# A change to a kernel

A Trainium2 kernel in raw Bass. Each change is traced through the code before it is run; then its result is given, and at the end why.

## The inputs

From the reference program:

~~~python
kernel_name = 'mk_xattn_ffn_d1_seqx_r2_16bc8c'
~~~

The reference program's inputs, by name, type and shape:

~~~text
x: float32 [4, 1024, 1024]
ctx_2048: float32 [4, 1024, 1024]
L0_ffn_pweight: float32 [1024, 1024, 4]
L0_ffn_nweight: float32 [1024, 1024, 4]
L0_ffn_exps: float32 [4]
L0_ffn_bexps: float32 [4]
L0_ffn_mask_weight: float32 [4]
L0_ffn_scale: float32 [1]
L0_ffn_pbias: float32 [1024, 4]
L0_ffn_nbias: float32 [1024, 4]
L0_ffn_biasscale: float32 [1]
~~~

## The kernel

This version passes the check below. Parts that the changes do not touch are left out, as marked.

~~~python
import math
from contextlib import ExitStack
import concourse.bass as bass
from concourse import mybir
ALU = mybir.AluOpType
ACT = mybir.ActivationFunctionType
AX_X = mybir.AxisListType.X
F32 = mybir.dt.float32
F16 = mybir.dt.float16
BF16 = mybir.dt.bfloat16
P = 128
B, SEQ, DM = 4, 1024, 1024
NT = SEQ // P
TILES = B * NT
H, D = 16, 64
KT_N = DM // P
NBITS = 4
EPS = 1e-5
SCALE = D ** -0.5
P_SCALE = 1024.0
MASKED = -1e30
ROUND = 1.5 * 2 ** 23
GROUP = 4
GROUPS = H // GROUP
HPJ = [4, 4, 2, 2, 1, 1, 1, 1]
HEAD_STRIDE = [128, 256, 512, 512, 1024, 1024, 1024, 1024]
V_PLACES, K_PLACES = 10, 9
WCH = 256
NWCH = DM // WCH
CHUNKS = 32
PAIRS = 4
class Job:
    def __init__(self, n, t, q, chunk0):
        self.n, self.t, self.q = n, t, q
        self.i = t % NT
        self.heads = HPJ[self.i]
        self.head0 = q * self.heads
        self.keys = (self.i + 1) * P
        self.par = n % 2
        blocks = self.heads * (self.i + 1)
        count = -(-blocks // 4)
        size = -(-blocks // count)
        self.chunks = [(chunk0 + c, range(size * c, min(size * c + size, blocks))) for c in range(count)]
        self.group = GROUPS * t + self.head0 // GROUP
        self.opens_group = self.head0 % GROUP == 0
        self.closes_group = (self.head0 + self.heads) % GROUP == 0
JOBS, FIRST = [], []
# ... lines 48 to 52 left out
LAST_OF_GROUP = [j.n for j in JOBS if j.closes_group]
def steps(t):
    return FIRST[t + 1] - FIRST[t]
def batch_end(t):
    return FIRST[(t // NT + 1) * NT]
def linear_plan(t):
    n = steps(t) if t < TILES else 0
    if t < 5:
        return []
    if t < 8:
        return [(t - 5, 0, n)]
    if t == 8:
        return [(3, 0, n // 2), (4, n // 2, n // 2)]
    return [(t - 4, 0, n)]
def y_plan(t):
    if t < 4 or t >= TILES:
        return []
    if t < 7:
        return [t - 4]
    if t == 7:
        return [3, 4]
    return [t - 3] + ([t - 2] if t == TILES - 1 else [])
TAIL = TILES - 4
MATMULS = 2 * 3 * KT_N
def matmuls_at(t, s):
    out = []
    for k, s0, n in linear_plan(t):
        if s0 <= s < s0 + n:
            out.append((k, MATMULS * (s - s0) // n, MATMULS * (s - s0 + 1) // n))
    return out
Y_HI, Y_LO = {4: 0, 8: 0, 16: 0}, {4: 1, 8: 2, 16: 2}
C_HI, C_LO = {4: 1, 8: 2, 16: 4}, {4: 2, 8: 4, 16: 6}
Q_STEPS = {4: (0, 1, 2, 3), 8: (1, 2, 4, 6), 16: (3, 5, 8, 11)}
BIAS = {4: 2, 8: 4, 16: 9}
Y_LATE = {0: (10, 12, 14), 4: (12, 13, 14), TILES - 3: (12, 13, 14)}
def q_at(t, s, part):
    if t + 2 >= TILES:
        return False
    late = {5: (6, 7, 9, 11), 6: (6, 7, 9, 11), 7: (6, 7, 9, 11), 8: (1, 2, 3, 3)}
    return s == late.get(t, Q_STEPS[steps(t)])[part]
def y_begun(t, s):
    late = [k for k in late_in(t) if Y_LATE[k][0] == s]
    return late + ([k for k in y_plan(t + 1) if k not in Y_LATE] if s == steps(t) - 1 else [])
def late_in(t):
    return [k for k in y_plan(t) if k in Y_LATE]
def y_at(t, s, part):
    return [k for k in y_plan(t)
            if s == (Y_LATE[k][part] if k in Y_LATE else (Y_HI, Y_LO)[part - 1][steps(t)])]
def weight_step(t, s):
    if t > 4 or (t == 4 and s >= CHUNKS + 2 - 24):
        return None
    return (0, 4, 8, 16, 24)[t] + s
def reached(eng, s, value):
    if value > 0:
        eng.wait_ge(s, value)
def build(nc, x, ctx_in, pweight, nweight, exps, bexps, mask_weight, scale, pbias, nbias, biasscale, out):
# ... lines 109 to 113 left out
    with ExitStack() as stack:
        def sb(name, shape, dt):
            return stack.enter_context(nc.sbuf_tensor(name, shape, dt))
        def sem(name):
            return stack.enter_context(nc.semaphore(name))
        wt = sb("wt", [P, 2, KT_N, DM], F16)
        v16 = sb("v16", [P, V_PLACES, H, 2 * D], F16)
        kt16 = sb("kt16", [P, K_PLACES, H, P], F16)
        ring = sb("ring", [P, NT, DM], F32)
        cin = sb("cin", [P, DM], F32)
        norm32 = sb("norm32", [P, DM], F32)
# ... lines 125 to 132 left out
        y16 = sb("y16", [P, 2, KT_N, P], F16)
        yt = sb("yt", [P, 2, 2 * KT_N, P], F16)
        bias_row = sb("bias_row", [P, DM], F32)
        id32 = sb("id32", [P, P], F32)
# ... lines 137 to 146 left out
        bvec = sb("bvec", [P, 8], F32)
        def as_f32(m, place):
            return m[:, place].rearrange("p h c -> p (h c)").bitcast(F32)
        pairs = [(as_f32(v16, 8), as_f32(v16, 9)), (as_f32(v16, 7), as_f32(kt16, 8)),
                 (as_f32(kt16, 7), as_f32(kt16, 6)), (as_f32(yt, 0), as_f32(yt, 1))]
        w32 = ring[:, 7, :]
        ones32 = y16[:, 0, 0:2, :].bitcast(F32).rearrange("p a b -> p (a b)")
        bits = y16[:, 1, 0, :].bitcast(F32).rearrange("p (a n) -> p a n", a=2)
        bdiag = norm32[:, :].rearrange("p (j q) -> p j q", j=8)
        coef = small[:, 14:18]
        slot = stack.enter_context(nc.psum_tensor("slot", [P, 2, 1024], F32))
        ptb = stack.enter_context(nc.psum_tensor("ptb", [P, 2, 512], F32))
        oacc = stack.enter_context(nc.psum_tensor("oacc", [P, GROUP, 2 * D], F32))
        ffnb = stack.enter_context(nc.psum_tensor("ffnb", [P, 512], F32))
# ... lines 161 to 164 left out
        k_in = [sem(f"k_in{r}") for r in range(2)]
        y_in = [sem(f"y_in{r}") for r in range(2)]
        w_in = [sem(f"w_in{r}") for r in range(PAIRS)]
        wt_in = sem("wt_in")
        out_done = [sem(f"out_done{r}") for r in range(4)]
        small_in = sem("small_in")
        s_done, mx_ready, p_done = sem("s_done"), sem("mx_ready"), sem("p_done")
# ... lines 172 to 175 left out
        y_stats, y_mv, y_rs, y_norm, y_hi, y_lo = (sem("y_" + n) for n in ("stats", "mv", "rs", "norm", "hi", "lo"))
        c_hi, c_lo = sem("c_hi"), sem("c_lo")
        bias_added, ffn_done, res_done = sem("bias_added"), sem("ffn_done"), sem("res_done")
        th_ready, d_ready, w_mul, w_sum, w_hi, w_lo = (
            sem("w_" + n) for n in ("tanh", "diff", "mul", "sum", "hi", "lo"))
        pool_const, coef_tanh, coef_step, bias_step = (
            sem(n) for n in ("pool_const", "coef_tanh", "coef_step", "bias_step"))
        bias_summed, bias_out = sem("bias_summed"), sem("bias_out")
        block = stack.enter_context(nc.Block())
        @block.sync
        def _(sp):
            def load_x(t):
                if t >= NT:
                    sp.wait_ge(out_done[(t - NT) % 4], 16 * ((t - NT) // 4 + 1))
                elif t == 7:
                    sp.wait_ge(w_lo, KT_N)
                sp.dma_start(ring[:, t % NT, :], x_t[t]).then_inc(x_in[t % 4], 16)
            def load_c(t):
                reached(sp, c_lo, t)
                sp.dma_start(cin[:, :], c_t[t]).then_inc(c_in, 16)
            def load_w(w):
                reached(sp, w_sum, w - PAIRS + 1)
                sp.dma_start(pairs[w % PAIRS][0], pw_t[w // NWCH, w % NWCH]).then_inc(w_in[w % PAIRS], 16)
                sp.dma_start(pairs[w % PAIRS][1], nw_t[w // NWCH, w % NWCH]).then_inc(w_in[w % PAIRS], 16)
            def turn_k(t):
                sp.wait_ge(c_lo, t + 1)
                if t >= K_PLACES:
                    sp.wait_ge(s_done, batch_end(t - K_PLACES))
                elif t >= 6:
                    sp.wait_ge(w_sum, CHUNKS)
                sp.dma_start_transpose(kt16[:, t % K_PLACES], v16[:, t % V_PLACES]).then_inc(k_in[t % 2], 16)
            def turn_q(t):
                sp.wait_ge(q_lo, t + 1)
                if t >= 2:
                    sp.wait_ge(s_done, FIRST[t - 1])
                sp.dma_start_transpose(qt[:, t % 2], q16[:, :, :]).then_inc(q_in[t % 2], 16)
            def swap_q(t):
                sp.wait_ge(q_in[t % 2], 16 * (t // 2 + 1))
                sp.dma_start(qs[0:D, t % 2], qt[D:P, t % 2]).then_inc(qs_in[t % 2], 16)
                sp.dma_start(qs[D:P, t % 2], qt[0:D, t % 2]).then_inc(qs_in[t % 2], 16)
            def turn_y(k):
                sp.wait_ge(y_lo, k + 1)
                if k < 2:
                    sp.wait_ge(w_sum, CHUNKS)
                else:
                    sp.wait_ge(ffn_done, 2 * (k - 2) + 2)
                sp.dma_start_transpose(yt[:, k % 2], y16[:, :, :, :].rearrange("p a k c -> p (a k) c")
                                       ).then_inc(y_in[k % 2], 16)
            def turn_w(o):
                sp.wait_ge(w_lo, o + 1)
                dst = wt[:, :, :, o * P:(o + 1) * P].rearrange("p a k c -> p (a k) c")
                sp.dma_start_transpose(dst, y16[:, :, :, :].rearrange("p a k c -> p (a k) c")).then_inc(wt_in, 16)
            def store(k):
                sp.wait_ge(res_done, 2 * k + 2)
                sp.dma_start(out_t[k], ring[:, k % NT, :]).then_inc(out_done[k % 4], 16)
            for at, src in ((0, exps), (4, bexps), (8, mask_weight), (12, scale), (13, biasscale)):
                n = src.shape[0]
                sp.dma_start(small[:, at:at + n], src.rearrange("(a n) -> a n", a=1).to_broadcast([P, n])
                             ).then_inc(small_in, 16)
            for k, src in enumerate((pbias, nbias)):
                sp.dma_start(bits[:, k, :], src.rearrange("(p j) n -> p (j n)", p=P)).then_inc(small_in, 16)
            load_x(0)
            load_c(0)
            load_x(1)
            load_w(0)
            load_x(2)
            load_w(1)
            turn_k(0)
            load_c(1)
            turn_q(0)
            swap_q(0)
            load_w(2)
            turn_k(1)
            load_c(2)
            turn_q(1)
            load_w(3)
            for t in range(TILES):
                n = steps(t)
                for s in range(n):
                    if s == 0:
                        if t >= 6:
                            for k, _, _ in linear_plan(t - 1)[-1:]:
                                store(k)
                        if t + 1 < TILES:
                            swap_q(t + 1)
                        if t == 8:
                            turn_y(4)
                    if s == (0 if 4 < t < 9 else n // 2):
                        ahead = {5: 7, 6: 8, 7: 9, 8: 10}.get(t, t + 3)
                        if t != 4 and ahead < TILES:
                            load_x(ahead)
                    if t == 8 and s == 3:
                        store(3)
                        load_x(11)
                    w = weight_step(t, s)
                    if w is not None:
                        if w >= 1 and w + 3 < CHUNKS:
                            load_w(w + 3)
                        if w >= 5 and w % NWCH == 1:
                            turn_w((w - 5) // NWCH)
                    if s == C_LO[n] and t + 3 < TILES:
                        load_c(t + 3)
                    for k in y_at(t, s, 2):
                        if k not in (4, TILES - 3):
                            turn_y(k)
                    if s == n - 1 and t + 2 < TILES:
                        turn_k(t + 2)
                        turn_q(t + 2)
            turn_y(TILES - 3)
# ... lines 285 to 288 left out
            for r in range(4):
                sp.wait_ge(out_done[r], 16 * TILES // 4)
        @block.tensor
        def _(pe):
            def scores(j):
                i, t = j.i, j.t
                if j.n == 0:
                    pe.wait_ge(bias_out, 2)
                reached(pe, p_done, j.n - 1)
                if j.q == 0:
                    pe.wait_ge(qs_in[t % 2], 32 * (t // 2 + 1))
                    pe.wait_ge(k_in[t % 2], 16 * (t // 2 + 1))
                place0 = t - i
                for hh in range(j.heads):
                    h, base = j.head0 + hh, hh * HEAD_STRIDE[i]
                    first = 0
                    while first <= i:
                        place = (place0 + first) % K_PLACES
                        end = min(i + 1, first // 4 * 4 + 4, first + K_PLACES - place)
                        dst = slot[:, j.par, base + first * P:base + end * P]
                        keys = kt16[:, place:place + end - first, h, :]
                        pe.matmul(dst, qt[:, t % 2, h, :], keys, start=True, stop=False, skip_group_check=True)
                        last = pe.matmul(dst, qs[:, t % 2, h, :], keys, start=False, stop=end <= i,
                                         skip_group_check=True)
                        first = end
                    last = pe.matmul(slot[:, j.par, base + i * P:base + (i + 1) * P], idb[:, :], maskb[:, :],
                                     start=False, stop=True, skip_group_check=True)
                last.then_inc(s_done, 1)
            def transpose_p(j):
                pe.wait_ge(p_done, j.n + 1)
                for c, blocks in j.chunks:
                    reached(pe, lo_done, c - 1)
                    for at, k in enumerate(blocks):
                        last = pe.transpose(ptb[:, c % 2, at * P:(at + 1) * P], p32[:, j.par, k * P:(k + 1) * P],
                                            id32[:, :])
                    last.then_inc(t_done, 1)
            def values(j):
                if j.opens_group:
                    reached(pe, osb_done, j.group)
                pe.wait_ge(lo_done, j.chunks[-1][0] + 1)
                for hh in range(j.heads):
                    h = j.head0 + hh
                    for blk in range(j.i + 1):
                        k = hh * (j.i + 1) + blk
                        cols = slice(k * P, (k + 1) * P)
                        v = v16[:, (j.t - j.i + blk) % V_PLACES, h]
                        pe.matmul(oacc[:, h % GROUP, :], pt_hi[:, j.par, cols], v,
                                  start=blk == 0, stop=False, skip_group_check=True)
                        last = pe.matmul(oacc[:, h % GROUP, 0:D], pt_lo[:, j.par, cols], v[:, 0:D],
                                         start=False, stop=blk == j.i, skip_group_check=True)
                last.then_inc(pv_done, 1)
            def linear(k, m0, m1, spare=None):
                for m in range(m0, m1):
                    half, r = divmod(m, 3 * KT_N)
                    term, kk = divmod(r, KT_N)
                    a, c = ((0, 0), (1, 0), (0, 1))[term]
                    if m == 0:
                        pe.wait_ge(y_in[k % 2], 16 * (k // 2 + 1))
                        if k == 0:
                            pe.wait_ge(wt_in, 16 * KT_N)
                    dst = ffnb[:, :] if spare is None or half == 0 else spare
                    if r == 0 and (spare is None or k > TAIL or half == 0):
                        reached(pe, res_done, 2 * k + half - (k > TAIL))
                    last = pe.matmul(dst, yt[:, k % 2, a * KT_N + kk, :], wt[:, c, kk, half * 512:half * 512 + 512],
                                     start=r == 0, stop=r == 3 * KT_N - 1)
                    if r == 3 * KT_N - 1:
                        last.then_inc(ffn_done, 1)
            pe.wait_ge(pool_const, 9)
            pe.wait_ge(bias_step, 18)
            for j in range(8):
                last = pe.matmul(slot[:, 0, j * P:(j + 1) * P], ones32[:, :], bdiag[:, j, :], start=True, stop=True)
            last.then_inc(bias_summed, 1)
            scores(JOBS[0])
            scores(JOBS[1])
            for j in JOBS:
                if j.n + 2 < len(JOBS):
                    scores(JOBS[j.n + 2])
                if j.n > 1:
                    values(JOBS[j.n - 2])
                transpose_p(j)
                for k, m0, m1 in matmuls_at(j.t, j.q):
                    linear(k, m0, m1)
            values(JOBS[-2])
            values(JOBS[-1])
            pe.wait_ge(p_done, len(JOBS))
            for k in range(TAIL, TILES):
                linear(k, 0, MATMULS, slot[:, 0, 0:512])
        @block.scalar
        def _(act):
            def exponentials(j):
                act.wait_ge(mx_ready, j.n + 1)
                for hh in range(j.heads):
                    base = hh * HEAD_STRIDE[j.i]
                    last = nc.scalar.activation(
                        p32[:, j.par, hh * j.keys:(hh + 1) * j.keys], slot[:, j.par, base:base + j.keys],
                        ACT.Exp, bias=mx[:, j.par, hh:hh + 1], scale=1.0,
                        accum_out=rowsum[:, j.t % 2, j.head0 + hh:j.head0 + hh + 1])
                last.then_inc(p_done, 1)
            def high_parts(j):
                reached(act, pv_done, j.n - 1)
                for c, blocks in j.chunks:
                    act.wait_ge(t_done, c + 1)
                    nc.scalar.activation(pt_hi[:, j.par, P * blocks.start:P * blocks.stop],
                                         ptb[:, c % 2, 0:P * len(blocks)], ACT.Copy, scale=P_SCALE
                                         ).then_inc(hi_done, 1)
            def output(g):
                act.wait_ge(pv_done, LAST_OF_GROUP[g] + 1)
                reached(act, osb_added, g - 1)
                nc.scalar.activation(osb[:, g % 2], oacc[:, :, :], ACT.Copy, scale=1.0 / P_SCALE
                                     ).then_inc(osb_done, 1)
            def q_split(t):
                act.wait_ge(q_norm, t + 1)
                if t > 0:
                    act.wait_ge(q_in[(t - 1) % 2], 16 * ((t - 1) // 2 + 1))
                nc.scalar.copy(q16[:, :, 0:D], norm32[:, :].rearrange("p (h d) -> p h d", d=D)).then_inc(q_hi, 1)
            def c_split(t):
                act.wait_ge(c_in, 16 * (t + 1))
                if t >= V_PLACES:
                    act.wait_ge(pv_done, batch_end(t - V_PLACES))
                elif t >= 7:
                    act.wait_ge(w_sum, CHUNKS)
                nc.scalar.copy(v16[:, t % V_PLACES, :, 0:D], cin[:, :].rearrange("p (h d) -> p h d", d=D)
                               ).then_inc(c_hi, 1)
            def y_split(k):
                act.wait_ge(y_norm, k + 1)
                if k == 0:
                    act.wait_ge(wt_in, 16 * KT_N)
                else:
                    act.wait_ge(y_in[(k - 1) % 2], 16 * ((k - 1) // 2 + 1))
                nc.scalar.copy(y16[:, 0, :, :], norm32[:, :].rearrange("p (k c) -> p k c", c=P)).then_inc(y_hi, 1)
            def weights_high(o):
                act.wait_ge(w_sum, NWCH * (o + 1))
                reached(act, wt_in, 16 * o)
                nc.scalar.copy(y16[:, 0, :, :], w32.rearrange("p (k c) -> p k c", c=P)).then_inc(w_hi, 1)
            def chunk_tanh(w):
                act.wait_ge(w_in[w % PAIRS], 32 * (w // PAIRS + 1))
                for half in pairs[w % PAIRS]:
                    last = nc.scalar.activation(half, half, ACT.Tanh, scale=0.5)
                last.then_inc(th_ready, 1)
            def weights(w):
                if w >= 5 and w % NWCH == 1:
                    weights_high((w - 5) // NWCH)
                if w < CHUNKS:
                    chunk_tanh(w)
            act.wait_ge(small_in, 16 * 7)
            nc.scalar.activation(coef, small[:, 8:12], ACT.Tanh, scale=0.5).then_inc(coef_tanh, 1)
            act.wait_ge(bias_summed, 1)
            nc.scalar.copy(bias_row[:, :].rearrange("p (q j) -> p j q", j=8)[:, 0:4, :],
                           slot[:, 0, 0:512].rearrange("p (j q) -> p j q", j=4)).then_inc(bias_out, 1)
            c_split(0)
            q_split(0)
            c_split(1)
            q_split(1)
            exponentials(JOBS[0])
            exponentials(JOBS[1])
            for j in JOBS:
                t, s = j.t, j.q
                if j.n > 1 and JOBS[j.n - 2].closes_group:
                    output(JOBS[j.n - 2].group)
                high_parts(j)
                if j.n + 2 < len(JOBS):
                    exponentials(JOBS[j.n + 2])
                w = weight_step(t, s)
                if w is not None:
                    weights(w)
                for k in y_at(t, s, 1):
                    y_split(k)
                if s == C_HI[steps(t)] and t + 2 < TILES:
# ... lines 457 to 463 left out
        def _(dve):
            def maxima(j):
                dve.wait_ge(s_done, j.n + 1)
                src = slot[:, j.par, :].rearrange("p (h c) -> p h c", c=HEAD_STRIDE[j.i])
                nc.vector.tensor_reduce(mx[:, j.par, 0:j.heads], src[:, 0:j.heads, 0:j.keys], AX_X, ALU.max,
                                        negate=True).then_inc(mx_ready, 1)
            def low_parts(j):
                for c, blocks in j.chunks:
                    dve.wait_ge(hi_done, c + 1)
                    cols = slice(P * blocks.start, P * blocks.stop)
                    nc.vector.scalar_tensor_tensor(pt_lo[:, j.par, cols], ptb[:, c % 2, 0:P * len(blocks)], P_SCALE,
                                                   pt_hi[:, j.par, cols], ALU.mult, ALU.subtract
                                                   ).then_inc(lo_done, 1)
            def reciprocals(g):
                dve.wait_ge(p_done, LAST_OF_GROUP[g] + 1)
                reached(dve, att_ready, g - 1)
                h0 = GROUP * (g % GROUPS)
                nc.vector.reciprocal(rinv[:, g % 2, :], rowsum[:, g // GROUPS % 2, h0:h0 + GROUP]
                                     ).then_inc(rinv_ready, 1)
# ... lines 483 to 489 left out
            def q_moments(t):
                dve.wait_ge(x_in[t % 4], 16 * (t // 4 + 1))
                moments(0, t, ring[:, t % NT, :], q_stats, q_mv, q_rs)
            def y_moments(k):
                dve.wait_ge(x1_ready, GROUPS * (k + 1))
                moments(1, k, ring[:, k % NT, :], y_stats, y_mv, y_rs)
            def q_split(t):
                dve.wait_ge(q_hi, t + 1)
                nc.vector.tensor_tensor(q16[:, :, D:2 * D], norm32[:, :].rearrange("p (h d) -> p h d", d=D),
                                        q16[:, :, 0:D], ALU.subtract).then_inc(q_lo, 1)
            def c_split(t):
                dve.wait_ge(c_hi, t + 1)
                v = v16[:, t % V_PLACES]
                nc.vector.tensor_tensor(v[:, :, D:2 * D], cin[:, :].rearrange("p (h d) -> p h d", d=D),
                                        v[:, :, 0:D], ALU.subtract).then_inc(c_lo, 1)
            def y_split(k):
                dve.wait_ge(y_hi, k + 1)
                nc.vector.tensor_tensor(y16[:, 1, :, :], norm32[:, :].rearrange("p (k c) -> p k c", c=P),
                                        y16[:, 0, :, :], ALU.subtract).then_inc(y_lo, 1)
            def result(k, half, spare=None):
                if half == 0:
                    dve.wait_ge(bias_added, k + 1)
                dve.wait_ge(ffn_done, 2 * k + half + 1)
                cols = ring[:, k % NT, 512 * half:512 * half + 512]
                src = ffnb[:, :] if spare is None or half == 0 else spare
                nc.vector.tensor_tensor(cols, src, cols, ALU.add).then_inc(res_done, 1)
            def weights_sum(w):
                a = pairs[w % PAIRS][0].rearrange("p (k n) -> p k n", n=NBITS)
                dve.wait_ge(d_ready, w + 1)
                nc.vector.tensor_tensor(a, a, coef.unsqueeze(1).to_broadcast([P, WCH, NBITS]), ALU.mult
                                        ).then_inc(w_mul, 1)
                reached(dve, w_lo, w // NWCH)
                dve.wait_ge(w_mul, w + 1)
                nc.vector.tensor_reduce(w32[:, w % NWCH * WCH:(w % NWCH + 1) * WCH], a, AX_X, ALU.add
                                        ).then_inc(w_sum, 1)
            def weights_low(o):
                dve.wait_ge(w_hi, o + 1)
                nc.vector.tensor_tensor(y16[:, 1, :, :], w32.rearrange("p (k c) -> p k c", c=P), y16[:, 0, :, :],
                                        ALU.subtract).then_inc(w_lo, 1)
            def weights(w):
                if w >= 5 and w % NWCH == 1:
                    weights_low((w - 5) // NWCH)
                if 1 <= w <= CHUNKS:
                    weights_sum(w - 1)
            links = [0]
            def bias_link(ins):
                links[0] += 1
                ins.then_inc(bias_step, 1)
                dve.wait_ge(bias_step, links[0])
            dve.wait_ge(coef_tanh, 1)
            bias_link(nc.vector.tensor_scalar(coef, coef, 0.5, 0.5, ALU.mult, ALU.add))
            bias_link(nc.vector.tensor_tensor(coef, coef, small[:, 0:4], ALU.mult))
            bias_link(nc.vector.tensor_scalar(coef, coef, small[:, 12:13], 0.5, ALU.mult, ALU.mult))
            bias_link(nc.vector.tensor_tensor(bits[:, 0, :], bits[:, 0, :], bits[:, 1, :], ALU.subtract))
            bit = bits[:, 0, :].rearrange("p (j n) -> p j n", n=NBITS)
            bias_link(nc.vector.tensor_scalar(bvec[:, :], bit[:, :, 0], small[:, 4:5], None, ALU.mult))
            for n in range(1, NBITS):
# ... lines 547 to 551 left out
            bias_link(nc.vector.tensor_scalar(bvec[:, :], bvec[:, :], ROUND, 1.0 / levels, ALU.subtract, ALU.mult))
            bias_link(nc.vector.tensor_scalar(bvec[:, :], bvec[:, :], small[:, 13:14], None, ALU.mult))
            assert links[0] == 12
            dve.wait_ge(pool_const, 9)
            for j in range(8):
                ins = nc.vector.tensor_scalar(bdiag[:, j, :], id32[:, :], bvec[:, j:j + 1], None, ALU.mult)
                if j >= 2:
                    ins.then_inc(bias_step, 1)
            dve.wait_ge(bias_summed, 1)
            nc.vector.tensor_copy(bias_row[:, :].rearrange("p (q j) -> p j q", j=8)[:, 4:8, :],
                                  slot[:, 0, 512:1024].rearrange("p (j q) -> p j q", j=4)).then_inc(bias_out, 1)
            q_moments(0)
            c_split(0)
            q_split(0)
            q_moments(1)
            c_split(1)
            q_split(1)
            maxima(JOBS[0])
            maxima(JOBS[1])
            for j in JOBS:
                t, s = j.t, j.q
                if j.n + 2 < len(JOBS):
                    maxima(JOBS[j.n + 2])
                if j.n > 1 and JOBS[j.n - 2].closes_group:
                    reciprocals(JOBS[j.n - 2].group)
                low_parts(j)
                w = weight_step(t, s)
                if w is not None:
                    weights(w)
                for k in y_at(t, s, 2):
                    y_split(k)
                if s == C_LO[steps(t)] and t + 2 < TILES:
# ... lines 584 to 603 left out
        def _(pool):
# ... lines 605 to 617 left out
            def q_prepare(t, y_before):
                deviation(0, t, q_mv, q_rs, 1.0 / SCALE ** 2)
                reached(pool, q_lo, t)
                reached(pool, y_lo, y_before)
                normalise(0, ring[:, t % NT, :], q_norm)
# ... lines 623 to 631 left out
            def add_attention(g):
                pool.wait_ge(osb_done, g + 1)
                reached(pool, x1_ready, g)
                o = osb[:, g % 2]
                nc.gpsimd.tensor_tensor(att[:, :, :], o[:, :, 0:D], o[:, :, D:2 * D], ALU.add).then_inc(osb_added, 1)
                pool.wait_ge(osb_added, g + 1)
                pool.wait_ge(rinv_ready, g + 1)
                nc.gpsimd.tensor_tensor(att[:, :, :], att[:, :, :],
                                        rinv[:, g % 2, :].unsqueeze(2).to_broadcast([P, GROUP, D]),
                                        ALU.mult).then_inc(att_ready, 1)
                pool.wait_ge(att_ready, g + 1)
                c0 = GROUP * D * (g % GROUPS)
                dst = ring[:, g // GROUPS % NT, c0:c0 + GROUP * D]
                nc.gpsimd.tensor_tensor(dst, dst, att[:, :, :].rearrange("p h d -> p (h d)"), ALU.add
                                        ).then_inc(x1_ready, 1)
            def difference(w):
                pool.wait_ge(th_ready, w + 1)
                a, c = pairs[w % PAIRS]
                nc.gpsimd.tensor_tensor(a, a, c, ALU.subtract).then_inc(d_ready, 1)
            nc.gpsimd.memset(id32[:, :], 0.0).then_inc(pool_const, 1)
            nc.gpsimd.memset(idb[:, :], 0.0).then_inc(pool_const, 1)
            nc.gpsimd.memset(maskb[:, :], 0.0).then_inc(pool_const, 1)
            nc.gpsimd.memset(ones32[:, :], 1.0).then_inc(pool_const, 1)
            nc.gpsimd.memset(half_neg[:, :], -0.5).then_inc(pool_const, 1)
            pool.wait_ge(pool_const, 5)
            for m in (id32, idb):
                nc.gpsimd.affine_select(out=m[:, :], in_=m[:, :], compare_op=ALU.not_equal, fill=1.0, base=0,
                                        pattern=[[-1, P]], channel_multiplier=1).then_inc(pool_const, 1)
            nc.gpsimd.affine_select(out=maskb[:, :], in_=maskb[:, :], compare_op=ALU.is_ge, fill=MASKED, base=0,
                                    pattern=[[-1, P]], channel_multiplier=1).then_inc(pool_const, 1)
            nc.gpsimd.memset(rowsum[:, :, :], 1.0).then_inc(pool_const, 1)
            pool.wait_ge(bias_summed, 1)
            q_prepare(0, 0)
            q_prepare(1, 0)
            made, q_made = 0, 2
            for j in JOBS:
                t, s = j.t, j.q
                w = weight_step(t, s)
                if w is not None and w < CHUNKS:
                    difference(w)
                if j.n > 1 and JOBS[j.n - 2].closes_group:
                    add_attention(JOBS[j.n - 2].group)
                if q_at(t, s, 1):
                    q_prepare(t + 2, made)
                    q_made += 1
                for k in y_plan(t):
# ... lines 678 to 689 left out
_INS = ['x', 'ctx_2048', 'L0_ffn_pweight', 'L0_ffn_nweight', 'L0_ffn_exps', 'L0_ffn_bexps', 'L0_ffn_mask_weight',
        'L0_ffn_scale', 'L0_ffn_pbias', 'L0_ffn_nbias', 'L0_ffn_biasscale']
def kernel(**inputs):
# ... lines 693 to 697 left out
    for name in _INS:
        a = _np.ascontiguousarray(inputs[name])
        arrays[f"in_{name}_dram"] = a
        args.append(nc.dram_tensor(f"in_{name}_dram", a.shape, mybir.dt.from_np(a.dtype), kind="ExternalInput").ap())
    args.append(nc.dram_tensor("out_0_dram", (B, SEQ, DM), F32, kind="ExternalOutput").ap())
# ... lines 703 to 706 left out
~~~

## The check

Each version is built for the chip and then run in the instruction-level simulator with its race detector on. The run must end, and the outputs must be finite and agree with the reference within bounds. A version can fail by a data race, a semaphore race, a deadlock, NaN or inf, wrong values, a read of memory that it has not written, or a refusal by the build. The simulator fills memory that was never written with NaN and refuses most reads of bytes that still belong to an earlier tile.

## Change 1, to the kernel above

~~~diff
--- before.py
+++ after.py
@@ -28,7 +28,8 @@
 WCH = 256
 NWCH = DM // WCH
 CHUNKS = 32
-PAIRS = 4
+UNITS = CHUNKS // 2
+PAIRS = 6
 class Job:
     def __init__(self, n, t, q, chunk0):
         self.n, self.t, self.q = n, t, q
@@ -56,21 +57,10 @@
 def batch_end(t):
     return FIRST[(t // NT + 1) * NT]
 def linear_plan(t):
-    n = steps(t) if t < TILES else 0
-    if t < 5:
+    return [(t - 4, 0, steps(t))] if 4 <= t < TILES else []
+def y_plan(t):
+    if t < 3 or t >= TILES:
         return []
-    if t < 8:
-        return [(t - 5, 0, n)]
-    if t == 8:
-        return [(3, 0, n // 2), (4, n // 2, n // 2)]
-    return [(t - 4, 0, n)]
-def y_plan(t):
-    if t < 4 or t >= TILES:
-        return []
-    if t < 7:
-        return [t - 4]
-    if t == 7:
-        return [3, 4]
     return [t - 3] + ([t - 2] if t == TILES - 1 else [])
 TAIL = TILES - 4
 MATMULS = 2 * 3 * KT_N
@@ -84,12 +74,9 @@
 C_HI, C_LO = {4: 1, 8: 2, 16: 4}, {4: 2, 8: 4, 16: 6}
 Q_STEPS = {4: (0, 1, 2, 3), 8: (1, 2, 4, 6), 16: (3, 5, 8, 11)}
 BIAS = {4: 2, 8: 4, 16: 9}
-Y_LATE = {0: (10, 12, 14), 4: (12, 13, 14), TILES - 3: (12, 13, 14)}
+Y_LATE = {TILES - 3: (12, 13, 14)}
 def q_at(t, s, part):
-    if t + 2 >= TILES:
-        return False
-    late = {5: (6, 7, 9, 11), 6: (6, 7, 9, 11), 7: (6, 7, 9, 11), 8: (1, 2, 3, 3)}
-    return s == late.get(t, Q_STEPS[steps(t)])[part]
+    return t + 2 < TILES and s == Q_STEPS[steps(t)][part]
 def y_begun(t, s):
     late = [k for k in late_in(t) if Y_LATE[k][0] == s]
     return late + ([k for k in y_plan(t + 1) if k not in Y_LATE] if s == steps(t) - 1 else [])
@@ -98,10 +85,6 @@
 def y_at(t, s, part):
     return [k for k in y_plan(t)
             if s == (Y_LATE[k][part] if k in Y_LATE else (Y_HI, Y_LO)[part - 1][steps(t)])]
-def weight_step(t, s):
-    if t > 4 or (t == 4 and s >= CHUNKS + 2 - 24):
-        return None
-    return (0, 4, 8, 16, 24)[t] + s
 def reached(eng, s, value):
     if value > 0:
         eng.wait_ge(s, value)
@@ -147,12 +130,13 @@
         bvec = sb("bvec", [P, 8], F32)
         def as_f32(m, place):
             return m[:, place].rearrange("p h c -> p (h c)").bitcast(F32)
-        pairs = [(as_f32(v16, 8), as_f32(v16, 9)), (as_f32(v16, 7), as_f32(kt16, 8)),
-                 (as_f32(kt16, 7), as_f32(kt16, 6)), (as_f32(yt, 0), as_f32(yt, 1))]
-        w32 = ring[:, 7, :]
+        pairs = [(as_f32(v16, 9), as_f32(v16, 8)), (as_f32(v16, 7), as_f32(kt16, 8)),
+                 (as_f32(kt16, 7), as_f32(kt16, 6)), (as_f32(v16, 6), as_f32(kt16, 5)),
+                 (ring[:, 7, :], ring[:, 6, :]), (as_f32(v16, 5), as_f32(yt, 0))]
+        coef_diag = as_f32(yt, 1)[:, 0:NBITS * P].rearrange("p (n q) -> p n q", n=NBITS)
         ones32 = y16[:, 0, 0:2, :].bitcast(F32).rearrange("p a b -> p (a b)")
         bits = y16[:, 1, 0, :].bitcast(F32).rearrange("p (a n) -> p a n", a=2)
-        bdiag = norm32[:, :].rearrange("p (j q) -> p j q", j=8)
+        bdiag = bias_row[:, :].rearrange("p (j q) -> p j q", j=8)
         coef = small[:, 14:18]
         slot = stack.enter_context(nc.psum_tensor("slot", [P, 2, 1024], F32))
         ptb = stack.enter_context(nc.psum_tensor("ptb", [P, 2, 512], F32))
@@ -165,7 +149,6 @@
         k_in = [sem(f"k_in{r}") for r in range(2)]
         y_in = [sem(f"y_in{r}") for r in range(2)]
         w_in = [sem(f"w_in{r}") for r in range(PAIRS)]
-        wt_in = sem("wt_in")
         out_done = [sem(f"out_done{r}") for r in range(4)]
         small_in = sem("small_in")
         s_done, mx_ready, p_done = sem("s_done"), sem("mx_ready"), sem("p_done")
@@ -176,8 +159,7 @@
         y_stats, y_mv, y_rs, y_norm, y_hi, y_lo = (sem("y_" + n) for n in ("stats", "mv", "rs", "norm", "hi", "lo"))
         c_hi, c_lo = sem("c_hi"), sem("c_lo")
         bias_added, ffn_done, res_done = sem("bias_added"), sem("ffn_done"), sem("res_done")
-        th_ready, d_ready, w_mul, w_sum, w_hi, w_lo = (
-            sem("w_" + n) for n in ("tanh", "diff", "mul", "sum", "hi", "lo"))
+        th_ready, d_ready, w_turned, w_hi, w_lo = (sem("w_" + n) for n in ("tanh", "diff", "turned", "hi", "lo"))
         pool_const, coef_tanh, coef_step, bias_step = (
             sem(n) for n in ("pool_const", "coef_tanh", "coef_step", "bias_step"))
         bias_summed, bias_out = sem("bias_summed"), sem("bias_out")
@@ -187,22 +169,22 @@
             def load_x(t):
                 if t >= NT:
                     sp.wait_ge(out_done[(t - NT) % 4], 16 * ((t - NT) // 4 + 1))
-                elif t == 7:
-                    sp.wait_ge(w_lo, KT_N)
+                elif t >= 6:
+                    sp.wait_ge(w_turned, UNITS)
                 sp.dma_start(ring[:, t % NT, :], x_t[t]).then_inc(x_in[t % 4], 16)
             def load_c(t):
                 reached(sp, c_lo, t)
                 sp.dma_start(cin[:, :], c_t[t]).then_inc(c_in, 16)
             def load_w(w):
-                reached(sp, w_sum, w - PAIRS + 1)
+                reached(sp, w_turned, (w - PAIRS) // 2 + 1)
                 sp.dma_start(pairs[w % PAIRS][0], pw_t[w // NWCH, w % NWCH]).then_inc(w_in[w % PAIRS], 16)
                 sp.dma_start(pairs[w % PAIRS][1], nw_t[w // NWCH, w % NWCH]).then_inc(w_in[w % PAIRS], 16)
             def turn_k(t):
                 sp.wait_ge(c_lo, t + 1)
                 if t >= K_PLACES:
                     sp.wait_ge(s_done, batch_end(t - K_PLACES))
-                elif t >= 6:
-                    sp.wait_ge(w_sum, CHUNKS)
+                elif t >= 5:
+                    sp.wait_ge(w_turned, UNITS)
                 sp.dma_start_transpose(kt16[:, t % K_PLACES], v16[:, t % V_PLACES]).then_inc(k_in[t % 2], 16)
             def turn_q(t):
                 sp.wait_ge(q_lo, t + 1)
@@ -216,68 +198,56 @@
             def turn_y(k):
                 sp.wait_ge(y_lo, k + 1)
                 if k < 2:
-                    sp.wait_ge(w_sum, CHUNKS)
+                    sp.wait_ge(w_turned, UNITS)
                 else:
                     sp.wait_ge(ffn_done, 2 * (k - 2) + 2)
                 sp.dma_start_transpose(yt[:, k % 2], y16[:, :, :, :].rearrange("p a k c -> p (a k) c")
                                        ).then_inc(y_in[k % 2], 16)
-            def turn_w(o):
-                sp.wait_ge(w_lo, o + 1)
-                dst = wt[:, :, :, o * P:(o + 1) * P].rearrange("p a k c -> p (a k) c")
-                sp.dma_start_transpose(dst, y16[:, :, :, :].rearrange("p a k c -> p (a k) c")).then_inc(wt_in, 16)
             def store(k):
                 sp.wait_ge(res_done, 2 * k + 2)
                 sp.dma_start(out_t[k], ring[:, k % NT, :]).then_inc(out_done[k % 4], 16)
+            load_x(0)
+            load_c(0)
             for at, src in ((0, exps), (4, bexps), (8, mask_weight), (12, scale), (13, biasscale)):
                 n = src.shape[0]
                 sp.dma_start(small[:, at:at + n], src.rearrange("(a n) -> a n", a=1).to_broadcast([P, n])
                              ).then_inc(small_in, 16)
             for k, src in enumerate((pbias, nbias)):
                 sp.dma_start(bits[:, k, :], src.rearrange("(p j) n -> p (j n)", p=P)).then_inc(small_in, 16)
-            load_x(0)
-            load_c(0)
+            load_w(0)
             load_x(1)
-            load_w(0)
-            load_x(2)
-            load_w(1)
             turn_k(0)
             load_c(1)
+            load_w(1)
             turn_q(0)
             swap_q(0)
-            load_w(2)
             turn_k(1)
             load_c(2)
             turn_q(1)
+            load_w(2)
             load_w(3)
+            load_x(2)
+            load_w(4)
+            load_w(5)
             for t in range(TILES):
                 n = steps(t)
                 for s in range(n):
                     if s == 0:
-                        if t >= 6:
-                            for k, _, _ in linear_plan(t - 1)[-1:]:
-                                store(k)
+                        if t >= 5:
+                            store(t - 5)
                         if t + 1 < TILES:
                             swap_q(t + 1)
-                        if t == 8:
-                            turn_y(4)
-                    if s == (0 if 4 < t < 9 else n // 2):
-                        ahead = {5: 7, 6: 8, 7: 9, 8: 10}.get(t, t + 3)
-                        if t != 4 and ahead < TILES:
-                            load_x(ahead)
-                    if t == 8 and s == 3:
-                        store(3)
-                        load_x(11)
-                    w = weight_step(t, s)
-                    if w is not None:
-                        if w >= 1 and w + 3 < CHUNKS:
-                            load_w(w + 3)
-                        if w >= 5 and w % NWCH == 1:
-                            turn_w((w - 5) // NWCH)
+                    if s == n // 2 and t + 3 < TILES:
+                        load_x(t + 3)
                     if s == C_LO[n] and t + 3 < TILES:
                         load_c(t + 3)
                     for k in y_at(t, s, 2):
-                        if k not in (4, TILES - 3):
+                        if k != TILES - 3:
                             turn_y(k)
+                    u = FIRST[t] + s + 3
+                    if u < UNITS:
+                        load_w(2 * u)
+                        load_w(2 * u + 1)
                     if s == n - 1 and t + 2 < TILES:
                         turn_k(t + 2)
                         turn_q(t + 2)
@@ -292,8 +262,6 @@
         def _(pe):
             def scores(j):
                 i, t = j.i, j.t
-                if j.n == 0:
-                    pe.wait_ge(bias_out, 2)
                 reached(pe, p_done, j.n - 1)
                 if j.q == 0:
                     pe.wait_ge(qs_in[t % 2], 32 * (t // 2 + 1))
@@ -345,7 +313,7 @@
                     if m == 0:
                         pe.wait_ge(y_in[k % 2], 16 * (k // 2 + 1))
                         if k == 0:
-                            pe.wait_ge(wt_in, 16 * KT_N)
+                            pe.wait_ge(w_lo, UNITS)
                     dst = ffnb[:, :] if spare is None or half == 0 else spare
                     if r == 0 and (spare is None or k > TAIL or half == 0):
                         reached(pe, res_done, 2 * k + half - (k > TAIL))
@@ -353,19 +321,34 @@
                                      start=r == 0, stop=r == 3 * KT_N - 1)
                     if r == 3 * KT_N - 1:
                         last.then_inc(ffn_done, 1)
+            def weights(u):
+                if u == 0:
+                    pe.wait_ge(coef_step, NBITS)
+                    pe.wait_ge(bias_out, 2)
+                reached(pe, w_lo, u)
+                pe.wait_ge(d_ready, 2 * u + 2)
+                for b in range(4):
+                    a = pairs[(2 * u + b // 2) % PAIRS][0].rearrange("p (k n) -> p k n", n=NBITS)
+                    for n in range(NBITS):
+                        last = pe.matmul(ffnb[:, b * P:(b + 1) * P], a[:, b % 2 * P:(b % 2 + 1) * P, n],
+                                         coef_diag[:, n, :], start=n == 0, stop=n == NBITS - 1)
+                last.then_inc(w_turned, 1)
             pe.wait_ge(pool_const, 9)
+            scores(JOBS[0])
+            scores(JOBS[1])
             pe.wait_ge(bias_step, 18)
             for j in range(8):
-                last = pe.matmul(slot[:, 0, j * P:(j + 1) * P], ones32[:, :], bdiag[:, j, :], start=True, stop=True)
+                bank = oacc[:, j, :] if j < 4 else ffnb[:, (j - 4) * P:(j - 3) * P]
+                last = pe.matmul(bank, ones32[:, :], bdiag[:, j, :], start=True, stop=True)
             last.then_inc(bias_summed, 1)
-            scores(JOBS[0])
-            scores(JOBS[1])
             for j in JOBS:
                 if j.n + 2 < len(JOBS):
                     scores(JOBS[j.n + 2])
                 if j.n > 1:
                     values(JOBS[j.n - 2])
                 transpose_p(j)
+                if j.n < UNITS:
+                    weights(j.n)
                 for k, m0, m1 in matmuls_at(j.t, j.q):
                     linear(k, m0, m1)
             values(JOBS[-2])
@@ -405,52 +388,50 @@
                 act.wait_ge(c_in, 16 * (t + 1))
                 if t >= V_PLACES:
                     act.wait_ge(pv_done, batch_end(t - V_PLACES))
-                elif t >= 7:
-                    act.wait_ge(w_sum, CHUNKS)
+                elif t >= 5:
+                    act.wait_ge(w_turned, UNITS)
                 nc.scalar.copy(v16[:, t % V_PLACES, :, 0:D], cin[:, :].rearrange("p (h d) -> p h d", d=D)
                                ).then_inc(c_hi, 1)
             def y_split(k):
                 act.wait_ge(y_norm, k + 1)
-                if k == 0:
-                    act.wait_ge(wt_in, 16 * KT_N)
-                else:
+                if k > 0:
                     act.wait_ge(y_in[(k - 1) % 2], 16 * ((k - 1) // 2 + 1))
                 nc.scalar.copy(y16[:, 0, :, :], norm32[:, :].rearrange("p (k c) -> p k c", c=P)).then_inc(y_hi, 1)
-            def weights_high(o):
-                act.wait_ge(w_sum, NWCH * (o + 1))
-                reached(act, wt_in, 16 * o)
-                nc.scalar.copy(y16[:, 0, :, :], w32.rearrange("p (k c) -> p k c", c=P)).then_inc(w_hi, 1)
+            def weights_high(u):
+                act.wait_ge(w_turned, u + 1)
+                nc.scalar.copy(wt[:, 0, u % 2 * 4:u % 2 * 4 + 4, u // 2 * P:(u // 2 + 1) * P],
+                               ffnb.rearrange("p (k c) -> p k c", c=P)).then_inc(w_hi, 1)
             def chunk_tanh(w):
                 act.wait_ge(w_in[w % PAIRS], 32 * (w // PAIRS + 1))
                 for half in pairs[w % PAIRS]:
                     last = nc.scalar.activation(half, half, ACT.Tanh, scale=0.5)
                 last.then_inc(th_ready, 1)
-            def weights(w):
-                if w >= 5 and w % NWCH == 1:
-                    weights_high((w - 5) // NWCH)
-                if w < CHUNKS:
-                    chunk_tanh(w)
+            c_split(0)
             act.wait_ge(small_in, 16 * 7)
             nc.scalar.activation(coef, small[:, 8:12], ACT.Tanh, scale=0.5).then_inc(coef_tanh, 1)
+            q_split(0)
+            chunk_tanh(0)
+            c_split(1)
+            q_split(1)
+            chunk_tanh(1)
+            exponentials(JOBS[0])
+            exponentials(JOBS[1])
             act.wait_ge(bias_summed, 1)
             nc.scalar.copy(bias_row[:, :].rearrange("p (q j) -> p j q", j=8)[:, 0:4, :],
-                           slot[:, 0, 0:512].rearrange("p (j q) -> p j q", j=4)).then_inc(bias_out, 1)
-            c_split(0)
-            q_split(0)
-            c_split(1)
-            q_split(1)
-            exponentials(JOBS[0])
-            exponentials(JOBS[1])
+                           oacc[:, :, :]).then_inc(bias_out, 1)
             for j in JOBS:
                 t, s = j.t, j.q
                 if j.n > 1 and JOBS[j.n - 2].closes_group:
                     output(JOBS[j.n - 2].group)
+                if 0 <= j.n - 1 < UNITS:
+                    weights_high(j.n - 1)
                 high_parts(j)
+                if j.n + 1 < UNITS:
+                    chunk_tanh(2 * j.n + 2)
                 if j.n + 2 < len(JOBS):
                     exponentials(JOBS[j.n + 2])
-                w = weight_step(t, s)
-                if w is not None:
-                    weights(w)
+                if j.n + 1 < UNITS:
+                    chunk_tanh(2 * j.n + 3)
                 for k in y_at(t, s, 1):
                     y_split(k)
                 if s == C_HI[steps(t)] and t + 2 < TILES:
@@ -513,33 +494,30 @@
                 cols = ring[:, k % NT, 512 * half:512 * half + 512]
                 src = ffnb[:, :] if spare is None or half == 0 else spare
                 nc.vector.tensor_tensor(cols, src, cols, ALU.add).then_inc(res_done, 1)
-            def weights_sum(w):
-                a = pairs[w % PAIRS][0].rearrange("p (k n) -> p k n", n=NBITS)
-                dve.wait_ge(d_ready, w + 1)
-                nc.vector.tensor_tensor(a, a, coef.unsqueeze(1).to_broadcast([P, WCH, NBITS]), ALU.mult
-                                        ).then_inc(w_mul, 1)
-                reached(dve, w_lo, w // NWCH)
-                dve.wait_ge(w_mul, w + 1)
-                nc.vector.tensor_reduce(w32[:, w % NWCH * WCH:(w % NWCH + 1) * WCH], a, AX_X, ALU.add
-                                        ).then_inc(w_sum, 1)
-            def weights_low(o):
-                dve.wait_ge(w_hi, o + 1)
-                nc.vector.tensor_tensor(y16[:, 1, :, :], w32.rearrange("p (k c) -> p k c", c=P), y16[:, 0, :, :],
-                                        ALU.subtract).then_inc(w_lo, 1)
-            def weights(w):
-                if w >= 5 and w % NWCH == 1:
-                    weights_low((w - 5) // NWCH)
-                if 1 <= w <= CHUNKS:
-                    weights_sum(w - 1)
+            def weights_low(u):
+                dve.wait_ge(w_hi, u + 1)
+                rows, cols = slice(u % 2 * 4, u % 2 * 4 + 4), slice(u // 2 * P, (u // 2 + 1) * P)
+                nc.vector.tensor_tensor(wt[:, 1, rows, cols], ffnb.rearrange("p (k c) -> p k c", c=P),
+                                        wt[:, 0, rows, cols], ALU.subtract).then_inc(w_lo, 1)
             links = [0]
             def bias_link(ins):
                 links[0] += 1
                 ins.then_inc(bias_step, 1)
                 dve.wait_ge(bias_step, links[0])
+            q_moments(0)
+            c_split(0)
             dve.wait_ge(coef_tanh, 1)
             bias_link(nc.vector.tensor_scalar(coef, coef, 0.5, 0.5, ALU.mult, ALU.add))
             bias_link(nc.vector.tensor_tensor(coef, coef, small[:, 0:4], ALU.mult))
             bias_link(nc.vector.tensor_scalar(coef, coef, small[:, 12:13], 0.5, ALU.mult, ALU.mult))
+            dve.wait_ge(pool_const, 9)
+            for n in range(NBITS):
+                nc.vector.tensor_scalar(coef_diag[:, n, :], id32[:, :], coef[:, n:n + 1], None, ALU.mult
+                                        ).then_inc(coef_step, 1)
+            q_split(0)
+            q_moments(1)
+            c_split(1)
+            q_split(1)
             bias_link(nc.vector.tensor_tensor(bits[:, 0, :], bits[:, 0, :], bits[:, 1, :], ALU.subtract))
             bit = bits[:, 0, :].rearrange("p (j n) -> p j n", n=NBITS)
             bias_link(nc.vector.tensor_scalar(bvec[:, :], bit[:, :, 0], small[:, 4:5], None, ALU.mult))
@@ -552,32 +530,24 @@
             bias_link(nc.vector.tensor_scalar(bvec[:, :], bvec[:, :], ROUND, 1.0 / levels, ALU.subtract, ALU.mult))
             bias_link(nc.vector.tensor_scalar(bvec[:, :], bvec[:, :], small[:, 13:14], None, ALU.mult))
             assert links[0] == 12
-            dve.wait_ge(pool_const, 9)
             for j in range(8):
                 ins = nc.vector.tensor_scalar(bdiag[:, j, :], id32[:, :], bvec[:, j:j + 1], None, ALU.mult)
                 if j >= 2:
                     ins.then_inc(bias_step, 1)
+            maxima(JOBS[0])
+            maxima(JOBS[1])
             dve.wait_ge(bias_summed, 1)
             nc.vector.tensor_copy(bias_row[:, :].rearrange("p (q j) -> p j q", j=8)[:, 4:8, :],
-                                  slot[:, 0, 512:1024].rearrange("p (j q) -> p j q", j=4)).then_inc(bias_out, 1)
-            q_moments(0)
-            c_split(0)
-            q_split(0)
-            q_moments(1)
-            c_split(1)
-            q_split(1)
-            maxima(JOBS[0])
-            maxima(JOBS[1])
+                                  ffnb.rearrange("p (j q) -> p j q", j=4)).then_inc(bias_out, 1)
             for j in JOBS:
                 t, s = j.t, j.q
                 if j.n + 2 < len(JOBS):
                     maxima(JOBS[j.n + 2])
                 if j.n > 1 and JOBS[j.n - 2].closes_group:
                     reciprocals(JOBS[j.n - 2].group)
+                if 0 <= j.n - 1 < UNITS:
+                    weights_low(j.n - 1)
                 low_parts(j)
-                w = weight_step(t, s)
-                if w is not None:
-                    weights(w)
                 for k in y_at(t, s, 2):
                     y_split(k)
                 if s == C_LO[steps(t)] and t + 2 < TILES:
@@ -660,17 +630,19 @@
             nc.gpsimd.affine_select(out=maskb[:, :], in_=maskb[:, :], compare_op=ALU.is_ge, fill=MASKED, base=0,
                                     pattern=[[-1, P]], channel_multiplier=1).then_inc(pool_const, 1)
             nc.gpsimd.memset(rowsum[:, :, :], 1.0).then_inc(pool_const, 1)
-            pool.wait_ge(bias_summed, 1)
             q_prepare(0, 0)
+            difference(0)
             q_prepare(1, 0)
+            difference(1)
             made, q_made = 0, 2
             for j in JOBS:
                 t, s = j.t, j.q
-                w = weight_step(t, s)
-                if w is not None and w < CHUNKS:
-                    difference(w)
+                if j.n + 1 < UNITS:
+                    difference(2 * j.n + 2)
                 if j.n > 1 and JOBS[j.n - 2].closes_group:
                     add_attention(JOBS[j.n - 2].group)
+                if j.n + 1 < UNITS:
+                    difference(2 * j.n + 3)
                 if q_at(t, s, 1):
                     q_prepare(t + 2, made)
                     q_made += 1
~~~

### Trace

1. Hunks in order.
- Constants: `UNITS = 16`, `PAIRS = 6`.
- Plans: `linear_plan` is k = t-4 from t = 4, and `y_plan` is k = t-3 from t = 3. The late tables shrink and `weight_step` goes.
- Buffers: six pairs over v16 5-9, kt16 5-8, ring 6-7 and yt 0. `coef_diag` is in yt 1, and `bdiag` moves from `norm32` to `bias_row`.
- Semaphores: `wt_in`, `w_mul` and `w_sum` go. `w_turned` comes, and `w_in` grows to six.
- sp: new waits, load order and weight prefetch; `turn_w` is gone.
- pe: bias sums go into `oacc`/`ffnb` after two scores; `weights(u)` goes into `ffnb`.
- act, dve: the prologue is reordered, and `weights_high`/`weights_low` write `wt` directly.
- pool: `wait_ge(bias_summed, 1)` is removed, and two differences run per job.

2. Job numbers. HPJ gives 4, 4, 8, 8, 16, 16, 16, 16 steps, so FIRST is 0, 4, 8, 16, 24, 40. Unit u runs at PE job u, so the last, 15, is the final job of tile 2.

3. Does the new product give the same layout? Formerly the transpose left wt[p, a, k, o*128+q] = W[o*128+q, k*128+p]. The Trainium skill's TensorE page says a matmul computes `lhsT.T @ rhs`. With lhsT `a[:, b % 2 * P:..., n]` and rhs `coef_diag[:, n, :]`, element (m, q) is a[q, m, n] times coef n, summed over four n. Unit 0 takes chunks 0, 1, which are k 0-3 of o = 0. Unit 1 takes chunks 2, 3, which are k 4-7. Unit 15 takes chunks 30, 31, which are o = 7, k 4-7. `u % 2 * 4` and `u // 2 * P` match. Block b uses pair 2u + b//2 and half b%2, which also agrees.

4. Accumulation flags: `start=n == 0` at b = 1 clears the bits of the whole `ffnb` bank, as the PSUM page says. Block b = 0 has already taken its fourth term by then, so only closed sums lose bits. The bias products are single matmuls with start and stop, so they accumulate nothing.

5. Is `ffnb` protected? The bias result is read by `tensor_copy`, which increments `bias_out`; `weights(0)` has `pe.wait_ge(bias_out, 2)`. Unit u+1 has `reached(pe, w_lo, u)` with its own index: unit 1 waits for w_lo 1, unit 15 for 15. ACT reads after `w_turned`, DVE after `w_hi`, so the two never share the bank. `linear(0)` starts after `pe.wait_ge(w_lo, UNITS)`, which orders both `ffnb` and `wt`.

6. Is `oacc` protected? ACT reads the bias from it, while `values(JOBS[0])` opens group 0 with no `osb_done` wait. It runs at PE job 2, after `weights(0)` at job 0 has waited for bias_out 2, so the read is over.

7. Pair reuse. `load_w(6)` waits w_turned (6-6)//2+1 = 1, and `load_w(7)` also 1: unit 0 is the reader of pairs 0, 1. `load_w(31)` uses pair 1 and waits 25//2+1 = 13; its previous holder is chunk 25, in unit 12, the thirteenth. For w < 6 the value is at most 0. Each load adds 32 to `w_in[w % 6]`, and tanh waits 32*(w//6+1). A reload follows `w_turned`, itself behind `d_ready` and `th_ready`, so no two loads share a pending count.

8. Do the borrowed places return before their owners write? `c_split` has `elif t >= 5`, covering v16 5-9. `turn_k` has the same bound, covering kt16 5-8, since 8 < K_PLACES. `load_x` has `t >= 6`, covering ring 6, 7. `turn_y` for k < 2 waits UNITS, covering yt 0 and `coef_diag`. Every borrowed address has an owner-side line.

9. Early aliases. `bdiag` is written by DVE; PE reads it after bias_step 18 (12 links plus six), and ACT and DVE overwrite `bias_row` only after `bias_summed`. Since `bdiag` has left `norm32`, pool's dropped wait has nothing left to guard there. `ones32` and `bits` sit in y16. The first `y_split` is in tile 3, and ACT passed `bias_summed` long before, so the dropped `wt_in` wait leaves no open reader. Later readers of `bias_row` follow PE job 0 through values, osb_done and pool; `add_bias` itself is left out.

10. `coef_diag` is made after three `bias_link`s, each of which waits for its own instruction, and after `pool_const` 9 for id32. PE reads it after coef_step 4. `rowsum`'s memset is still ahead of ACT through PE's `pool_const` 9, s_done and mx_ready.

11. Can the prologue lock? sp: `turn_k(0)` needs c_lo 1, from c_in, with no weights involved. ACT's `chunk_tanh(0)` needs `load_w(0)`, issued before `turn_k(0)`; `chunk_tanh(1)` needs `load_w(1)`, behind only c_lo 1. Pool's `difference(0)` comes before `q_prepare(1)`, and its th_ready 1 comes before ACT's `c_split(1)`. DVE finishes q_lo 2 and bdiag before `maxima(JOBS[0])`. PE issues both scores before waiting on bias_step, and exponentials precede ACT's `bias_summed` wait. No cycle closes.

12. Can the loop lock? Take job 6. ACT's `weights_high(5)` needs PE unit 5, which needs d_ready 12: chunk 11 is differenced at pool job 4, from tanh at ACT job 4. PE unit 6 needs w_lo 6, from DVE job 6, after `maxima(JOBS[8])`, whose scores PE issued at the start of job 6. Chunk 14 is wanted at ACT job 6; sp loads it at index 4 (u = 7), waiting w_turned 5 from PE job 4. Before it stand `turn_q(2)` and `swap_q(2)`, needing q_lo 3 from job 3. At the end, chunk 31 is tanhed at job 14 and loaded at sp index 12. All dependences point to earlier work.

13. New tile schedule: at t = 3, `turn_y(0)` at s = 2 is sp index 18, past unit 15. At t = 5, s = 0 `store(0)` follows the linear of tile 4, and at s = 8 `load_x(8)` waits for that store. This is the pattern the old code ran from t = 9, with every step count. `y_prepare` and the loop around it are partly left out, so their waits cannot be read.

14. Legality: `weights_low` has one PSUM input and one SBUF input; ACT writes f16 to SBUF; matmuls write fp32 within one bank. `as_f32(yt, 1)` has 1024 words, and 512 are used. `ffnb.rearrange` is called on the tensor without an index, where old lines index first; the rearrange form on a tensor exists, so this remains only a small build risk. SBUF gains no tensor.

15. Forecast: a pass is expected. The riskiest new access is PE's rewriting of `ffnb` by `weights(u)` while ACT and DVE drain it, and `reached(pe, w_lo, u)` together with `pe.wait_ge(bias_out, 2)` closes it. Residual doubt lies in the left-out y and bias lines and in the unindexed `ffnb.rearrange`.

Verdict before the run: it passes the check (chance of passing: 86 in 100).

### Result

The version passed the check. It also gave the right result on a Trainium2 chip.

## Why change 1 passed

A near version failed with a data race:

~~~text
PsumBankConflict: PSUM bank conflict (core 0): DVE READ(ffnb) and the earlier PE WRITE(ffnb) both use PSUM bank 7, partitions 0-31, and nothing orders them: the earlier instruction is PE instruction #51 and engine DVE is only synchronized with PE instructions through #32.
Prior Instruction I-774 :  PE Matmult out=[dt.float32@ffnb_set:[[512, 128], [1, 128]]] in=[dt.float32@yt_set+1280:[[2048, 128], [1, 128]], dt.float32@v16_set+9218:[[10240, 128], [4, 128]]] start_tensor_calc=False stop_tensor_calc=False tile_size=(128, 128) tile_position=(0, 0) 
[cut]
~~~

From that version to this one:

~~~diff
--- before.py
+++ after.py
@@ -292,6 +292,4 @@
                     last.then_inc(t_done, 1)
             def values(j):
-                if j.n == 0:
-                    pe.wait_ge(bias_out, 2)
                 if j.opens_group:
                     reached(pe, osb_done, j.group)
@@ -325,4 +323,7 @@
                         last.then_inc(ffn_done, 1)
             def weights(u):
+                if u == 0:
+                    pe.wait_ge(coef_step, NBITS)
+                    pe.wait_ge(bias_out, 2)
                 reached(pe, w_lo, u)
                 pe.wait_ge(d_ready, 2 * u + 2)
~~~

The weak place is `ffnb`, which now holds the upper four bias products and then the first weight block. DVE copies the bias out with `tensor_copy` after `bias_summed`. PE meanwhile can pass `scores(JOBS[2])` and `transpose_p` on `p_done`, which ACT raises before its own `bias_summed` wait. Neither needs the copy. Only `pe.wait_ge(bias_out, 2)` at `u == 0` makes PE's overwrite wait for it.

The near version put that wait in `values(j)` at `j.n == 0`, which PE reaches at job 2, after `weights(0)` and `weights(1)`. The message fits the count: 24 score matmuls and 8 bias products make #32; 12 more score matmuls, 4 transposes and three weight matmuls make #51. Its operands, `v16_set+9218` and `yt_set+1280`, are pair 0 and `coef_diag`, both at n = 2. The DVE read, known only through #32, is very likely the bias copy, since `maxima(JOBS[2])` would already have waited on later PE work.

The message states the deciding rule, two engines on one bank with nothing ordering them. The Trainium skill's PSUM page adds that such overlap is a hardware error. The near version on a chip: not run. The moved wait also protects `oacc`, since `weights(0)` precedes `values(JOBS[0])`.

The trace in hindsight. Step 5 decided it, by naming `pe.wait_ge(bias_out, 2)` as what shields the bias in `ffnb`; step 6 correctly drew the `oacc` protection from the same wait. The recounts hold: unit 15 ends tile 2, chunk 31 waits for w_turned 13, chunk 14 for 5, and bias_step reaches 18. The result settles step 14's doubt that the build might refuse the unindexed `ffnb.rearrange`, and the doubt over `y_prepare` and `add_bias`, on which steps 9 and 13 rested in part. Step 12's q_lo 3 from job 3 used `q_at`, its DVE call being left out.

To carry over. When a prologue result is moved into a PSUM bank that later work reuses, find the first instruction that overwrites the bank in that engine's order, and check that the wait for the result's readers stands before it and not before a later user of a neighbouring bank.
